# Rescheduling the third-piece gate, SiLU and scaling work of the last token tile across the Pool, Scalar and Vector engines

A Trainium2 kernel in raw Bass, reviewed for correctness before it was run.

## The reference

~~~python
import numpy as np
import jax
import jax.numpy as jnp
def _softmax(x, axis=-1):
    return jax.nn.softmax(x, axis=axis)
def _gelu(x):
    return jax.nn.gelu(x, approximate=True)
def _silu(x):
    return jax.nn.silu(x)
def _sigmoid(x):
    return jax.nn.sigmoid(x)
def _layernorm(x, axis=-1, eps=1e-05):
    m = jnp.mean(x, axis=axis, keepdims=True)
    v = jnp.var(x, axis=axis, keepdims=True)
    return (x - m) / jnp.sqrt(v + eps)
def _scatter_add(tgt, idx, src, axis=0):
    return tgt.at[idx].add(src)
def _segment_sum(src, seg, n):
    return jax.ops.segment_sum(src, seg, n)
kernel_name = 'mk_adaln_ffn_d1_seqx_r8_f404a4'
def setup_inputs(seed: int=0):
    np.random.seed(seed)
    _w = jnp.asarray
    def _rec_inputs():
        import jax
        import jax.numpy as jnp
        _rk = jax.random.key(seed)
        x = -0.000125 + 0.9999 * jax.random.normal(jax.random.fold_in(_rk, 1), (128, 32, 512), jnp.float32)
        _lenS = 32 - jax.random.randint(jax.random.fold_in(_rk, 7), (128,), 0, max(1, 32 // 4) + 1, jnp.int32)
        _lenS2 = 32 - jax.random.randint(jax.random.fold_in(_rk, 8), (128,), 0, max(1, 32 // 4) + 1, jnp.int32)
        cond_128 = 0.0061147 + 1.02565 * jax.random.normal(jax.random.fold_in(_rk, 11), (128, 128), jnp.float32)
        fside_S_0 = -0.022604 + 0.987366 * jax.random.normal(jax.random.fold_in(_rk, 12), (32,), jnp.float32)
        return (x, cond_128, fside_S_0)
    x, cond_128, fside_S_0 = _rec_inputs()
    def _L0_cond_setup():
        import jax, jax.numpy as jnp
        import numpy as np
        from jax import lax
        N, C_IN, L = (32, 32, 512)
        C_OUT, K, GROUPS = (32, 9, 4)
        C_DIM, PAD, STRIDE = (128, 4, 1)
        key = jax.random.key(seed)
        k1, k2, k3, k4, k5 = jax.random.split(key, 5)
        x = jax.random.normal(k1, (N, C_IN, L), dtype=jnp.float32)
        c = jax.random.normal(k2, (N, C_DIM), dtype=jnp.float32)
        weight = jax.random.normal(k3, (C_OUT, C_IN // GROUPS, K), dtype=jnp.float32)
        c_weight = jax.random.normal(k4, (C_OUT, C_DIM), dtype=jnp.float32)
        bias = jax.random.normal(k5, (C_OUT,), dtype=jnp.float32)
        return {'x': x, 'c': c, 'weight': weight, 'c_weight': c_weight, 'bias': bias}
    _L0_cond_all = _L0_cond_setup()
    _L0_cond_in = {k: v for k, v in _L0_cond_all.items() if k in ('weight', 'c_weight')}
    del _L0_cond_all
    def _L0_ffn_setup():
        import jax, jax.numpy as jnp
        import numpy as np
        HIDDEN = 512
        INTER = 1376
        B, S = (2, 256)
        QMAX = 127.0
        def fake_quant(t, axis):
            s = jnp.max(jnp.abs(t), axis=axis, keepdims=True) / QMAX
            s = jnp.maximum(s, 1e-08)
            q = jnp.clip(jnp.round(t / s), -QMAX - 1.0, QMAX) * s
            return t + jax.lax.stop_gradient(q - t)
        def qlinear(x, w):
            xq = fake_quant(x, axis=-1)
            wq = fake_quant(w, axis=1)
            return jnp.einsum('bsh,oh->bso', xq, wq)
        key = jax.random.key(seed)
        k0, k1, k2, k3 = jax.random.split(key, 4)
        x = jax.random.normal(k0, (B, S, HIDDEN), dtype=jnp.float32)
        sc_h = 1.0 / np.sqrt(HIDDEN)
        sc_i = 1.0 / np.sqrt(INTER)
        w_gate = jax.random.normal(k1, (INTER, HIDDEN), dtype=jnp.float32) * sc_h
        w_up = jax.random.normal(k2, (INTER, HIDDEN), dtype=jnp.float32) * sc_h
        w_down = jax.random.normal(k3, (HIDDEN, INTER), dtype=jnp.float32) * sc_i
        return {'x': x, 'w_gate': w_gate, 'w_up': w_up, 'w_down': w_down}
    _L0_ffn_all = _L0_ffn_setup()
    _L0_ffn_in = {k: v for k, v in _L0_ffn_all.items() if k in ('w_gate', 'w_up', 'w_down')}
    del _L0_ffn_all
    return {'x': x, 'cond_128': cond_128, 'fside_S_0': fside_S_0, 'L0_cond_weight': _L0_cond_in['weight'], 'L0_cond_c_weight': _L0_cond_in['c_weight'], 'L0_ffn_w_gate': _L0_ffn_in['w_gate'], 'L0_ffn_w_up': _L0_ffn_in['w_up'], 'L0_ffn_w_down': _L0_ffn_in['w_down']}
def reference(x, cond_128, fside_S_0, L0_cond_weight, L0_cond_c_weight, L0_ffn_w_gate, L0_ffn_w_up, L0_ffn_w_down):
    import jax
    import jax.numpy as jnp
    def _L0_cond_ref(x, c, weight, c_weight, bias):
        import jax, jax.numpy as jnp
        import numpy as np
        from jax import lax
        N, C_IN, L = (32, 32, 512)
        C_OUT, K, GROUPS = (32, 9, 4)
        C_DIM, PAD, STRIDE = (128, 4, 1)
        out = lax.conv_general_dilated(x, weight, window_strides=(STRIDE,), padding=[(PAD, PAD)], dimension_numbers=('NCH', 'OIH', 'NCH'), feature_group_count=GROUPS)
        ctx = jnp.einsum('nd,od->no', c, c_weight)
        out = out + ctx[:, :, None] + bias[None, :, None]
        return out
    def _L0_ffn_ref(x, w_gate, w_up, w_down):
        import jax, jax.numpy as jnp
        import numpy as np
        HIDDEN = 512
        INTER = 1376
        B, S = (2, 256)
        QMAX = 127.0
        def fake_quant(t, axis):
            s = jnp.max(jnp.abs(t), axis=axis, keepdims=True) / QMAX
            s = jnp.maximum(s, 1e-08)
            q = jnp.clip(jnp.round(t / s), -QMAX - 1.0, QMAX) * s
            return t + jax.lax.stop_gradient(q - t)
        def qlinear(x, w):
            xq = fake_quant(x, axis=-1)
            wq = fake_quant(w, axis=1)
            return jnp.einsum('bsh,oh->bso', xq, wq)
        gate = qlinear(x, w_gate)
        up = qlinear(x, w_up)
        h = jax.nn.silu(gate) * up
        return qlinear(h, w_down)
    x = x + _L0_ffn_ref(_L0_cond_ref(x, cond_128, L0_cond_weight, L0_cond_c_weight, fside_S_0), L0_ffn_w_gate, L0_ffn_w_up, L0_ffn_w_down)
    return x
_drawn_inputs = setup_inputs
def setup_inputs(seed=0):
    import zlib
    import numpy as np
    out = dict(_drawn_inputs(seed))
    spreads = {}
    factors = {}
    for name, (base, spread) in spreads.items():
        noise = np.random.default_rng([zlib.crc32(name.encode()), seed]).standard_normal(out[name].shape)
        drawn = base * np.exp(spread * noise) if base else spread * noise
        out[name] = jnp.asarray(drawn.astype(out[name].dtype))
    for name, factor in factors.items():
        out[name] = (out[name] * factor).astype(out[name].dtype)
    return out
~~~

## The kernel before

This version passed the check below.

Parts that the change does not touch are left out, as marked.

~~~python
from contextlib import ExitStack
import concourse.bass as bass
from concourse import mybir
ALU = mybir.AluOpType
ACT = mybir.ActivationFunctionType
F32 = mybir.dt.float32
BF16 = mybir.dt.bfloat16
I16 = mybir.dt.int16
AX_X = mybir.AxisListType.X
P = 128
QMAX = 127.0
SMALLEST_SCALE = 1e-8
MAGIC = 12582912.0
LOW = 0x4200
PAD = 4
STEP = 14
def adaln_ffn(nc, x, x_windows, cond_ctx_bias, taps_cut, w_gate_up, w_down, out):
    N, C, L = x.shape
    BLOCK = 4 * PAD
    CI = P // BLOCK
    GROUPS = C // CI
    INTER = w_gate_up.shape[0]
    assert N == P and CI == 8 and L == 512
    KT = L // P
    JT = -(-INTER // P)
    TAIL = INTER - (JT - 1) * P
    REACH = BLOCK + 2 * PAD
    SPAN = 512 // CI
    SPANS = L // SPAN
    PER_SPAN = SPAN // BLOCK
    LEAST = 2 * PAD
    LEFT = LEAST - 2 * PAD
    WIDTH = LEFT + REACH
    SLOTS = GROUPS * SPANS
    SHARED = STEP - LEAST
    WINDOWS = (SPAN - LEAST) // STEP + 1
    CUT_WIDTH = LEAST + 2 * SHARED
    SLAB = SPANS * WINDOWS * N
    assert x_windows.shape == (GROUPS, P, SPANS, WINDOWS * N) and STEP * (WINDOWS - 1) + BLOCK == SPAN + 2 * PAD
    assert taps_cut.shape == (P, GROUPS * CI * CUT_WIDTH)
    TPG = CI * P
    TILES = C
    PIECES = ((0, 512), (512, 512), (1024, INTER - 1024))
    NP = len(PIECES)
    HALF = L // 2
    H_BUFS, SG_BUFS, HQ_BUFS, HQT_BUFS, XO_BUFS, YQ_BUFS, WDQ_BUFS = 3, 2, 2, 6, 4, 4, 2
    LAG = 4
    LATE = 8
    W_SLOTS = 10
    LAST_BY_DVE = PIECES[2][0]
    FRONT = 8
    with ExitStack() as ctx:
        def sb(name, shape, dt=F32):
            return ctx.enter_context(nc.sbuf_tensor(name, shape, dt))
        def sem(name):
            return ctx.enter_context(nc.semaphore(name))
# ... lines 57 to 59 left out
        wd_scale_row = sb("wd_scale_row", [P, L])
        gu_scale_row = sb("gu_scale_row", [P, 2, INTER])
        sg_mem = sb("sg_mem", [P, SG_BUFS * INTER])
        slab0 = sb("slab0", [P, SLAB])
        slab1 = sb("slab1", [P, SLAB])
# ... lines 65 to 95 left out
        W_WORDS = 2 * L
        W_LOW = 6
# ... lines 98 to 103 left out
        W_LAST = hq_mem.shape[1] - INTER
        assert W_LAST >= W_WORDS * 5
        wd_in = [slab0[:, INTER * i:INTER * (i + 1)] for i in range(KT - 1)] + [hq_mem[:, W_LAST:]]
        HQ_WORDS = JT * P // 2
        assert 3 * INTER <= SLAB and WDQ_BUFS * HQ_WORDS <= XO_BUFS * L
        wdq = [xo_mem[:, b * HQ_WORDS:(b + 1) * HQ_WORDS].bitcast(BF16) for b in range(WDQ_BUFS)]
        h = [h_mem[:, b * INTER:(b + 1) * INTER] for b in range(H_BUFS)]
        sg = [sg_mem[:, b * INTER:(b + 1) * INTER] for b in range(SG_BUFS)]
        hq = [hq_mem[:, b * HQ_WORDS:(b + 1) * HQ_WORDS].bitcast(BF16) for b in range(HQ_BUFS)]
        hq_t = [hq_mem[:, b * HQ_WORDS:(b + 1) * HQ_WORDS].bitcast(BF16).rearrange("p (j n) -> p j n", n=P)
# ... lines 114 to 120 left out
        banks = [ctx.enter_context(nc.psum_tensor(f"bank{i}", [P, 512], F32)) for i in range(8)]
# ... lines 122 to 127 left out
        BY_ACT = [2, 3, 4, 5] + list(range(SPANS, 2 * SPANS + 2)) + [SLOTS - 1]
        BY_DVE = [q for q in range(SLOTS) if q not in BY_ACT]
        BY_DVE_LATE = min(q for q in BY_DVE if q >= 2 * SPANS)
# ... lines 131 to 172 left out
        gate_scaled = sem("gate_scaled")
        silu_done = sem("silu_done")
        silu_scaled = sem("silu_scaled")
        h_ready = sem("h_ready")
        h_max_ready = sem("h_max_ready")
# ... lines 178 to 195 left out
        ROW_PARTS = ((0, 4), (4, 8), (8, JT))
        XQ_USES = [("scales", 0, 0), ("scales", 0, 1), ("tokens", 0, 0), ("scales", 1, 0), ("scales", 1, 1),
                   ("scales", 2, 0), ("scales", 2, 1)]
        XQ_BANKS = [gate_bank[0], gate_bank[1], gate_bank[0], gate_bank[1], up_bank[1], down_bank[1], down_bank[0]]
        W_LATE = 6
        SCALED_BY_POOL = (2, 4, 6, JT - 1)
        BY_PE = 2
# ... lines 203 to 208 left out
        SPANS_AT = {0: [10], 1: [11], 2: [12, 13], 3: [14, 15]}
        SPANS_AT.update({5 + i: [16 + i] for i in range(SPANS)})
        SPANS_AT.update({17 + i: [24 + 2 * i, 25 + 2 * i] for i in range(SPANS // 2)})
        CHANNELS_AT = {0: [2, 3], 1: [4], 2: [5], 3: [6], 4: [7]}
        CHANNELS_AT.update({first + i: [c + 2 * i, c + 2 * i + 1]
                            for first, c in ((6, CI), (13, 2 * CI), (21, 3 * CI)) for i in range(CI // 2)})
        EARLY_CHANNELS_AT = {6: CHANNELS_AT.pop(6)}
        LOADS_AT = {4: [16, 17], 5: [18], 6: [19], 7: [20], 8: [21], 9: [22], 10: [23],
                    11: [24], 12: [25], 13: [26], 14: [27], 16: [28], 17: [29], 18: [30], 19: [31]}
        DOWN_AT = {-1: [0], 0: [1], 1: [2], 2: [3]}
        DOWN_ROW_AT = 3
        def down_at(i):
            return DOWN_AT.get(i, [])
        SHIFTS_AT = {1: [9], 2: [10, 11], 3: [12, 13], 4: [14, 15], 5: [16], 6: [17], 20: [31]}
        EARLY_FOLDS_AT = {6: [15]}
        FOLDS_AT = {3: [9], 4: [11], 5: [13]}
        FOLDS_AT.update({i: [q for q in at if q % 2] for i, at in SPANS_AT.items() if at[0] >= 2 * SPANS + 2 and at[-1] % 2})
        FOLDS_AT[7] = [2 * SPANS + 1]
        FOLDS_AT.pop(20)
# ... lines 228 to 358 left out
                store(i)
            for half in range(2):
                store_last(half)
            for b in range(XO_BUFS):
                sp.wait_ge(stored[b], 16 * ((TILES - LATE) // XO_BUFS))
            sp.wait_ge(late_stored, 16 * (LATE + 1))
        @block.gpsimd
        def _(pool):
            pool.memset(ident[:, :], 0.0).then_inc(ident_step, 1)
            pool.memset(ident_bf[:, :], 0.0).then_inc(ident_step, 1)
            pool.wait_ge(ident_step, 2)
            for m in (ident, ident_bf):
                pool.affine_select(out=m[:, :], in_=m[:, :], compare_op=ALU.not_equal, fill=1.0, base=0,
                                   pattern=[[-1, P]], channel_multiplier=1).then_inc(ident_step, 1)
            def scale_w(j, n):
                assert j in SCALED_BY_POOL
                r = rows(j)
                pool.wait_ge(gu_max_ready, j + n)
                pool.tensor_scalar(gu_scale[0:r, j:j + n, :], gu_max[0:r, j:j + n, :], 1.0 / QMAX, SMALLEST_SCALE,
                                   ALU.mult, ALU.max).then_inc(gu_scale_ready, n)
            def round_w(j):
                r = rows(j)
                pool.wait_ge(gu_inv_ready, j + 1)
                for m in range(2):
                    wj = w_in[j % W_SLOTS][0:r, m, :]
                    last = pool.tensor_scalar(wj, wj, gu_inv[0:r, j, m:m + 1], MAGIC + LOW, ALU.mult, ALU.add)
                last.then_inc(w_rounded, 1)
            def convert_down(o):
                pool.wait_ge(d_rounded, o + 1)
                if o >= WDQ_BUFS:
                    pool.wait_ge(wd_turned[o % WDQ_BUFS], 16 * (o // WDQ_BUFS))
                pool.tensor_scalar(wdq[o % WDQ_BUFS][:, 0:INTER], wd_in[o], -MAGIC, 1.0, ALU.add, ALU.mult)\
                    .then_inc(wdq_ready, 1)
            def convert_y(n):
                g, c = divmod(n, CI)
                pool.wait_ge(y_rounded, n + 1)
                if n >= BY_PE + YQ_BUFS:
                    pool.wait_ge(yq_turned[n % YQ_BUFS], 16 * ((n - BY_PE) // YQ_BUFS))
                pool.tensor_scalar(yq[:, n % YQ_BUFS, :], y[g][:, c, :], -MAGIC, 1.0, ALU.add, ALU.mult)\
                    .then_inc(yq_ready, 1)
            for b in range(WDQ_BUFS):
                pool.memset(wdq[b][:, INTER:JT * P], 0.0).then_inc(pad_zero, 1)
            def shift_span(q):
                g, i = divmod(q, SPANS)
                span = y[g][:, :, SPAN * i:SPAN * (i + 1)]
                pool.wait_ge(shift_ready, 1)
                pool.wait_ge(conv_copied, BY_ACT.index(q) + 1)
                pool.tensor_tensor(span, span, shift[:, CI * g:CI * (g + 1)].unsqueeze(2).broadcast_to([P, CI, SPAN]),
                                   ALU.add).then_inc(y_shifted, 1)
            round_w(0)
            round_w(1)
            scale_w(2, 2)
            shift_span(2)
            shift_span(3)
            round_w(2)
            shift_span(4)
            shift_span(5)
            scale_w(4, 2)
            for j in range(3, 6):
                round_w(j)
            scale_w(6, 1)
            for j in range(6, JT - 1):
                round_w(j)
            scale_w(JT - 1, 1)
            round_w(JT - 1)
            def scale_silu(i, p):
                at, n = PIECES[p]
                s = sg[i % SG_BUFS][:, at:at + n]
                if i == 0:
                    pool.wait_ge(xq_copied, use("scales", p, 1) + 1)
                pool.wait_ge(silu_done, NP * i + p + 1)
                pool.tensor_tensor(s, s, gu_scale_row[:, 1, at:at + n], ALU.mult).then_inc(silu_scaled, 1)
            def add_residual(i):
                if i < TILES - LATE:
                    pool.wait_ge(residual_in[i % XO_BUFS], 16 * (i // XO_BUFS + 1))
                else:
                    pool.wait_ge(late_residuals_in, 16)
                pool.wait_ge(down_scaled, i + 1)
                pool.tensor_tensor(xo_of(i), xo_of(i), down_out[:, i % 2, :], ALU.add).then_inc(out_ready, 1)
            for i in range(TILES):
                if i != 1:
                    scale_silu(i, 0)
                if i >= LAG + 1:
                    add_residual(i - LAG - 1)
                scale_silu(i, 1)
                if i == 0:
                    pool.wait_ge(w_turned, JT)
                    for b in range(HQ_BUFS):
                        pool.memset(hq[b][:, INTER:JT * P], 0.0).then_inc(pad_zero, 1)
                    shift_span(8)
                for o in down_at(i - 1):
                    convert_down(o)
                for n in EARLY_CHANNELS_AT.get(i, []):
                    convert_y(n)
                scale_silu(i, 2)
                if i == 0:
                    scale_silu(1, 0)
                for n in CHANNELS_AT.get(i, []):
                    convert_y(n)
                for q in SHIFTS_AT.get(i, []):
                    shift_span(q)
            for i in range(TILES - LAG - 1, TILES - 2):
                add_residual(i)
        @block.scalar
        def _(act):
            act.dma_start(small_sb[:, :], cond_ctx_bias).then_inc(small_in, 16)
            act.dma_start(toeplitz_cut[:, 0, :, :].rearrange("p c o -> p (c o)"), taps_cut[:, 0:CI * CUT_WIDTH]).then_inc(taps_in, 16)
            act.wait_ge(small_in, 16)
            act.activation(silu_trial[:, :], small_sb[:, 0:1], ACT.Silu)
            def copy_span(q):
                g, i = divmod(q, SPANS)
                if i == 0 and g == 2:
                    act.wait_ge(yq_ready, CI - BY_PE)
                    act.wait_ge(xq_turned, use("tokens", 0, 0) + 1)
                act.wait_ge(conv_done, q + 1)
                act.activation(y[g][:, :, SPAN * i:SPAN * (i + 1)],
                               conv_bank(q)[:, :].rearrange("p (c l) -> p c l", c=CI), ACT.Copy).then_inc(conv_copied, 1)
            def round_y(n):
                g, c = divmod(n, CI)
                yc = y[g][:, c, :]
                act.wait_ge(x_inv_ready, g + 1)
                act.activation(yc, yc, ACT.Copy, bias=MAGIC + (LOW if n < BY_PE else 0), scale=x_inv[:, n:n + 1])\
                    .then_inc(y_rounded, 1)
            def round_down(o):
                act.wait_ge(d_inv_ready, o + 1)
                act.activation(wd_in[o], wd_in[o], ACT.Copy, bias=MAGIC, scale=d_inv[:, o:o + 1])\
                    .then_inc(d_rounded, 1)
            def copy_gate_up(j):
                r = rows(j)
                act.wait_ge(w_turned, j + 1)
                src = w_bank_of(j)[:, :].bitcast(I16).rearrange("p (m k r) -> p m k r", m=2, k=KT)
                act.activation(wgu_t[:, :, :, P * j:P * j + r].rearrange("p m k r -> p (m k) r"),
                               src[:, :, :, 0:r].rearrange("p m k r -> p (m k) r"), ACT.Copy, bias=-float(LOW))\
                    .then_inc(w_copied, 1)
            def copy_xq(n):
                kind, part, m = XQ_USES[n]
                act.wait_ge(xq_turned, n + 1)
                bank = xq_bank_of(n)
                if kind == "scales":
                    first, last = P * ROW_PARTS[part][0], min(P * ROW_PARTS[part][1], INTER)
                    act.activation(gu_scale_row[:, m, first:last], bank[:, 0:last - first], ACT.Copy).then_inc(xq_copied, 1)
                else:
                    act.activation(xq_t[:, 0, :, 2 * P * m:2 * P * (m + 1)],
                                   bank[:, :].bitcast(I16).rearrange("p (k t) -> p k t", k=KT), ACT.Copy,
                                   bias=-float(LOW)).then_inc(xq_copied, 1)
            def copy_down_row():
                act.wait_ge(wd_row_turned, 1)
                act.activation(wd_scale_row[:, :], down_bank[1][:, :], ACT.Copy).then_inc(wd_row_copied, 1)
            copy_span(2)
            copy_span(3)
            copy_gate_up(0)
            copy_gate_up(1)
            copy_span(4)
            copy_span(5)
            copy_xq(0)
            copy_xq(1)
            copy_gate_up(2)
            copy_gate_up(3)
            round_y(0)
            round_y(1)
            copy_gate_up(4)
            copy_xq(2)
            copy_gate_up(5)
            copy_gate_up(6)
            copy_gate_up(7)
            copy_xq(3)
            def silu(i, p):
                at, n = PIECES[p]
                s = sg[i % SG_BUFS][:, at:at + n]
                act.wait_ge(gate_scaled, NP * i + p + 1)
                act.activation(s, s, ACT.Silu, scale=x_scale[:, i:i + 1]).then_inc(silu_done, 1)
            def round_h(i):
                hi = h[i % H_BUFS][:, LAST_BY_DVE if i == TILES - 1 else 0:]
                act.wait_ge(h_inv_ready, i + 1)
                act.activation(hi, hi, ACT.Copy, bias=MAGIC, scale=h_inv[:, i:i + 1]).then_inc(h_rounded, 1)
            def convert_h(i):
                act.wait_ge(h_rounded, i + 1)
                if i >= HQ_BUFS:
                    act.wait_ge(hq_turned[(i - HQ_BUFS) % HQT_BUFS], 16 * ((i - HQ_BUFS) // HQT_BUFS + 1))
                first = LAST_BY_DVE if i == TILES - 1 else 0
                act.activation(hq[i % HQ_BUFS][:, first:INTER], h[i % H_BUFS][:, first:], ACT.Copy, bias=-MAGIC)\
                    .then_inc(hq_ready, 1)
            silu(0, 0)
            copy_xq(4)
            copy_span(8)
            copy_gate_up(8)
            silu(0, 1)
            copy_gate_up(9)
            copy_span(9)
            copy_gate_up(10)
            copy_xq(5)
            for o in down_at(-1):
                round_down(o)
            copy_xq(6)
            for i in range(TILES):
                if i > 1:
                    silu(i, 0)
                if i:
                    silu(i, 1)
                if i == DOWN_ROW_AT + 1:
                    copy_down_row()
                for o in down_at(i - 1) if i else []:
                    round_down(o)
                if i == TILES - 1:
                    silu(i, 2)
                if i:
                    round_h(i - 1)
                for n in EARLY_CHANNELS_AT.get(i, []):
                    round_y(n)
                if i < TILES - 1:
                    silu(i, 2)
                if i == 0:
                    silu(1, 0)
                if i == GROUP_3_AT:
                    convert_h(i - 1)
                for n in CHANNELS_AT.get(i, []):
                    round_y(n)
                for q in SPANS_AT.get(i, []):
                    if q in BY_ACT:
                        copy_span(q)
                if i and i != GROUP_3_AT:
                    convert_h(i - 1)
            round_h(TILES - 1)
            convert_h(TILES - 1)
        @block.vector
        def _(dve):
            def scale_of(top, scale, top_ready, scale_ready, n):
                dve.wait_ge(top_ready, n)
                dve.tensor_scalar(scale, top, 1.0 / QMAX, SMALLEST_SCALE, ALU.mult, ALU.max).then_inc(scale_ready, 1)
            def inverse_of(scale, inv, scale_ready, inv_ready, n):
                dve.wait_ge(scale_ready, n)
                dve.reciprocal(inv, scale).then_inc(inv_ready, 1)
            def weights_top(j):
                r = rows(j)
                dve.wait_ge(w_tile_in[j % W_SLOTS], 16 * (j // W_SLOTS + 1))
                dve.tensor_reduce(gu_max[0:r, j, :], w_in[j % W_SLOTS][0:r, :, :], AX_X, ALU.max,
                                  apply_absolute_value=True).then_inc(gu_max_ready, 1)
            def weights_scale(j, n):
                assert j not in SCALED_BY_POOL
                r = rows(j)
                dve.wait_ge(gu_max_ready, j + n)
                dve.tensor_scalar(gu_scale[0:r, j:j + n, :], gu_max[0:r, j:j + n, :], 1.0 / QMAX, SMALLEST_SCALE,
                                  ALU.mult, ALU.max).then_inc(gu_scale_ready, n)
            def weights_inverse(j, n):
                r = rows(j)
                dve.wait_ge(gu_scale_ready, j + n)
                dve.reciprocal(gu_inv[0:r, j:j + n, :], gu_scale[0:r, j:j + n, :]).then_inc(gu_inv_ready, n)
            def weights_down(o):
                dve.wait_ge(wd_tile_in[o], 16)
                dve.tensor_reduce(d_max[:, o:o + 1], wd_in[o], AX_X, ALU.max,
                                  apply_absolute_value=True).then_inc(d_max_ready, 1)
                scale_of(d_max[:, o:o + 1], d_scale[:, o:o + 1], d_max_ready, d_scale_ready, o + 1)
                inverse_of(d_scale[:, o:o + 1], d_inv[:, o:o + 1], d_scale_ready, d_inv_ready, o + 1)
            def add_shift(q):
                g, i = divmod(q, SPANS)
                if q == BY_DVE_LATE or (i == 0 and g == 3):
                    dve.wait_ge(yq_ready, CI * (1 if g == 2 else 3) - BY_PE)
                    dve.wait_ge(xq_turned, use("tokens", 0, 0) + 1)
                dve.wait_ge(conv_done, q + 1)
                dve.tensor_tensor(y[g][:, :, SPAN * i:SPAN * (i + 1)],
                                  conv_bank(q)[:, :].rearrange("p (c l) -> p c l", c=CI),
                                  shift[:, CI * g:CI * (g + 1)].unsqueeze(2).broadcast_to([P, CI, SPAN]),
                                  ALU.add).then_inc(y_ready, 1)
            def fold_y(q):
                g, i = divmod(q, SPANS)
                if q in BY_ACT:
                    dve.wait_ge(y_shifted, BY_ACT.index(q) + 1)
                else:
                    dve.wait_ge(y_ready, BY_DVE.index(q) + 1)
                dve.tensor_reduce(y_part[:, g % 2, :, i // 2:i // 2 + 1], y[g][:, :, SPAN * (i - 1):SPAN * (i + 1)],
                                  AX_X, ALU.max, apply_absolute_value=True).then_inc(y_part_ready, 1)
            def group_top(g):
                dve.wait_ge(y_part_ready, SPANS // 2 * (g + 1))
                dve.tensor_reduce(y_max[:, g % 2, :], y_part[:, g % 2, :, :], AX_X, ALU.max).then_inc(y_max_ready, 1)
            def group_scale(g):
                scale_of(y_max[:, g % 2, :], x_scale[:, CI * g:CI * (g + 1)], y_max_ready, x_scale_ready, g + 1)
            def group_inverse(g):
                cols = slice(CI * g, CI * (g + 1))
                inverse_of(x_scale[:, cols], x_inv[:, cols], x_scale_ready, x_inv_ready, g + 1)
            weights_top(0)
            dve.wait_ge(small_in, 16)
            dve.wait_ge(ctx_done, 1)
            dve.tensor_tensor(shift[:, :], xq_bank[0][:, 0:C], small_sb[:, N + C:N + 2 * C],
                              ALU.add).then_inc(shift_ready, 1)
            weights_top(1)
            weights_scale(0, 2)
            weights_inverse(0, 2)
            weights_top(2)
            dve.wait_ge(shift_ready, 1)
            add_shift(0)
            add_shift(1)
            weights_top(3)
            fold_y(1)
            weights_inverse(2, 2)
            weights_top(4)
            fold_y(3)
            weights_top(5)
            fold_y(5)
            weights_inverse(4, 2)
            add_shift(6)
            add_shift(7)
            fold_y(7)
            group_top(0)
            group_scale(0)
            group_inverse(0)
            weights_top(6)
            weights_inverse(6, 1)
            weights_top(7)
            weights_scale(7, 1)
            weights_inverse(7, 1)
            weights_top(8)
            weights_top(9)
            weights_scale(8, 2)
            weights_inverse(8, 2)
            def scale_gate(i, p):
                at, n = PIECES[p]
                if i == 0:
                    dve.wait_ge(xq_copied, use("scales", p, 1) + 1)
                if i >= SG_BUFS:
                    dve.wait_ge(h_ready, NP * (i - SG_BUFS) + p + 1)
                dve.wait_ge(gate_done, NP * i + p + 1)
                dve.tensor_tensor(sg[i % SG_BUFS][:, at:at + n], gate_bank[(NP * i + p) % 2][:, 0:n], gu_scale_row[:, 0, at:at + n],
                                  ALU.mult).then_inc(gate_scaled, 1)
            def multiply_up(i, p):
                at, n = PIECES[p]
                if i >= H_BUFS:
                    dve.wait_ge(hq_ready, i - H_BUFS + 1)
                dve.wait_ge(up_done, NP * i + p + 1)
                dve.wait_ge(silu_scaled, NP * i + p + 1)
                dve.scalar_tensor_tensor(h[i % H_BUFS][:, at:at + n], up_bank[(NP * i + p) % 2][:, 0:n], x_scale[:, i:i + 1],
                                         sg[i % SG_BUFS][:, at:at + n], ALU.mult, ALU.mult).then_inc(h_ready, 1)
            def token_scales(i):
                one = slice(i, i + 1)
                dve.wait_ge(h_ready, NP * (i + 1))
                dve.tensor_reduce(h_max[:, one], h[i % H_BUFS], AX_X, ALU.max, apply_absolute_value=True)\
                    .then_inc(h_max_ready, 1)
                scale_of(h_max[:, one], h_scale[:, one], h_max_ready, h_scale_ready, i + 1)
                inverse_of(h_scale[:, one], h_inv[:, one], h_scale_ready, h_inv_ready, i + 1)
            def scale_down(i):
                if i == 0:
                    dve.wait_ge(wd_row_copied, 1)
                if i >= 2:
                    dve.wait_ge(out_ready, i - 1)
                dve.wait_ge(down_done, i + 1)
                dve.scalar_tensor_tensor(down_out[:, i % 2, :], down_bank_of(i)[:, :], h_scale[:, i:i + 1],
                                         wd_scale_row[:, :], ALU.mult, ALU.mult).then_inc(down_scaled, 1)
            def folds(spans):
                for q in spans:
                    fold_y(q)
                    if q % SPANS == SPANS - 1:
                        group_top(q // SPANS)
                        group_scale(q // SPANS)
                        group_inverse(q // SPANS)
            for i in range(TILES):
                scale_gate(i, 0)
                if i:
                    multiply_up(i - 1, 2)
                else:
                    weights_top(JT - 1)
                scale_gate(i, 1)
                if i == 0:
                    weights_inverse(JT - 1, 1)
                if i == TILES - 1:
                    scale_gate(i, 2)
                if i == 1:
                    multiply_up(i, 0)
                if i:
                    token_scales(i - 1)
                else:
                    for o in down_at(-1):
                        weights_down(o)
                folds(EARLY_FOLDS_AT.get(i, []))
                if i == 0:
                    for o in down_at(0):
                        weights_down(o)
                if i != 1:
                    multiply_up(i, 0)
                if i == 0:
                    multiply_up(i, 1)
                if LAG < i < TILES - 1:
                    scale_down(i - LAG)
                if i < TILES - 1:
                    scale_gate(i, 2)
                for q in SPANS_AT.get(i, []):
                    if q in BY_DVE:
                        add_shift(q)
                if i:
                    multiply_up(i, 1)
                folds(FOLDS_AT.get(i, []))
                if i == LAG:
                    scale_down(0)
                for o in down_at(i) if i else []:
                    weights_down(o)
            def last_quantize():
                i = TILES - 1
                hi = h[i % H_BUFS][:, 0:LAST_BY_DVE]
                dve.wait_ge(h_inv_ready, i + 1)
                dve.tensor_scalar(hi, hi, h_inv[:, i:i + 1], MAGIC, ALU.mult, ALU.add).then_inc(last_h_rounded, 1)
                dve.wait_ge(hq_turned[(i - HQ_BUFS) % HQT_BUFS], 16 * ((i - HQ_BUFS) // HQT_BUFS + 1))
                dve.wait_ge(last_h_rounded, 1)
                dve.tensor_scalar(hq[i % HQ_BUFS][:, 0:LAST_BY_DVE], hi, -MAGIC, 1.0, ALU.add, ALU.mult).then_inc(last_hq_ready, 1)
            multiply_up(TILES - 1, 2)
            token_scales(TILES - 1)
            last_quantize()
            for i in range(TILES - LAG - 1, TILES - 1):
                scale_down(i)
            def finish_last_but_one():
                i = TILES - 2
                dve.wait_ge(late_residuals_in, 16)
                dve.wait_ge(down_scaled, i + 1)
                dve.tensor_tensor(xo_of(i), xo_of(i), down_out[:, i % 2, :], ALU.add).then_inc(last_but_one_ready, 1)
            finish_last_but_one()
            def finish_last(half):
                i = TILES - 1
                cols = slice(HALF * half, HALF * (half + 1))
                part = sg[(i - 1) % SG_BUFS][:, cols]
                dve.wait_ge(last_down_done, half + 1)
                dve.scalar_tensor_tensor(part, gate_bank[half][:, 0:HALF], h_scale[:, i:i + 1],
                                         wd_scale_row[:, cols], ALU.mult, ALU.mult).then_inc(last_down_scaled, 1)
                dve.wait_ge(last_down_scaled, half + 1)
                dve.tensor_tensor(xo_of(i)[:, cols], xo_of(i)[:, cols], part, ALU.add).then_inc(last_ready, 1)
            for half in range(2):
                finish_last(half)
        @block.tensor
        def _(pe):
            def conv_span(q):
                g, i = divmod(q, SPANS)
                pe.wait_ge(span_in[q], 16)
                if i == 0 and g < 3:
                    pe.wait_ge((taps_in, taps_rest_in, taps_cut_in)[g], 16)
                if q >= 4:
                    conv_bank_free(pe, conv_before(q))
                out_span = conv_bank(q)[:, :].rearrange("p (c l) -> p c l", c=CI)
                for k in range(WINDOWS):
                    lo, hi = max(STEP * k - SHARED, 0), min(STEP * (k + 1), SPAN)
                    tap = 0 if k else SHARED
                    last = pe.matmul(out_span[:, :, lo:hi], span_windows(g, i)[:, k, :],
                                     toeplitz_cut[:, g, :, tap:tap + hi - lo],
                                     start=(k == 0), stop=(k == WINDOWS - 1), skip_group_check=True)
                last.then_inc(conv_done, 1)
            def turn_gate_up(j):
                r = rows(j)
                pe.wait_ge(w_rounded, j + 1)
                if W_LATE <= j < W_LATE + 2:
                    conv_bank_free(pe, FRONT - 2 + j - W_LATE)
                elif j >= 2:
                    pe.wait_ge(w_copied, j - 1)
                dst = halves(w_bank_of(j)).rearrange("p (m k r) -> p m k r", m=2, k=KT)
                for m in range(2):
                    for k in range(KT):
                        last = pe.transpose(dst[:, m, k, 0:r], low_half(w_in[j % W_SLOTS][0:r, m, P * k:P * (k + 1)]),
                                            ident_bf[0:r, 0:r])
                last.then_inc(w_turned, 1)
            def spread(bank, column, n):
                for t in range(n):
                    last = pe.transpose(bank[:, P * t:P * (t + 1)], column(t).broadcast_to([P, P]), ident[:, :])
                return last
            def turn_xq(n):
                kind, part, m = XQ_USES[n]
                if n >= use("scales", 2, 0):
                    pe.wait_ge(w_copied, JT - 1 + n - use("scales", 2, 0))
                elif xq_bank_of(n) is up_bank[1]:
                    pe.wait_ge(w_copied, W_LATE)
                elif n >= 2:
                    pe.wait_ge(xq_copied, n - 1)
                elif n == 0:
                    pe.wait_ge(shift_ready, 1)
                bank = xq_bank_of(n)
                if kind == "scales":
                    first, last = ROW_PARTS[part]
                    pe.wait_ge(gu_scale_ready, last)
                    for j in range(first, last):
                        r = rows(j)
                        turned = pe.transpose(bank[:, P * (j - first):P * (j - first) + r],
                                              gu_scale[0:r, j, m:m + 1].broadcast_to([r, P]), ident[0:r, 0:r])
                    turned.then_inc(xq_turned, 1)
                else:
                    pe.wait_ge(y_rounded, BY_PE)
                    dst = halves(bank).rearrange("p (k c n) -> p k c n", k=KT, c=2)
                    for k in range(KT):
                        for c in range(2):
                            last = pe.transpose(dst[:, k, c, :], low_half(y[0][:, c, P * k:P * (k + 1)]),
                                                ident_bf[:, :])
                    last.then_inc(xq_turned, 1)
            def turn_down_row():
                pe.wait_ge(d_scale_ready, KT)
                pe.wait_ge(xq_copied, use("scales", 2, 0) + 1)
                spread(down_bank[1], lambda t: d_scale[:, t:t + 1], KT).then_inc(wd_row_turned, 1)
            def run_empty(n):
                for _ in range(n):
                    pe.matmul(conv_bank(9)[:, 0:P], ident_bf[:, :], ident_bf[:, :], start=True, stop=True)
            pe.wait_ge(ident_step, 4)
            run_empty(24)
            pe.wait_ge(small_in, 16)
            pe.matmul(xq_bank[0][:, 0:C], small_sb[:, 0:N], small_sb[:, N:N + C], start=True, stop=True)\
                .then_inc(ctx_done, 1)
# ... lines 855 to 875 left out
            def gate_or_up(i, m, p):
                bank, done, free = ((gate_bank, gate_done, gate_scaled), (up_bank, up_done, h_ready))[m]
                at, cols = PIECES[p]
                n = NP * i + p
                if n >= 2:
                    pe.wait_ge(free, n - 1)
# ... lines 882 to 891 left out
                for k in range(KT):
                    last = pe.matmul(bank[n % 2][:, 0:cols], xq_t[:, g, k, P * c:P * (c + 1)],
                                     wgu_t[:, m, k, at:at + cols], start=(k == 0), stop=(k == KT - 1))
                last.then_inc(done, 1)
            def down(i):
# ... lines 897 to 946 left out
            def down_last(half):
                i = TILES - 1
                if half == 0:
                    pe.wait_ge(hq_turned[i % HQT_BUFS], 16 * (i // HQT_BUFS + 1))
                    pe.wait_ge(gate_scaled, NP * TILES)
                for j in range(JT):
                    r = rows(j)
# ... lines 954 to 958 left out
def kernel(x, cond_128, fside_S_0, L0_cond_weight, L0_cond_c_weight, L0_ffn_w_gate, L0_ffn_w_up, L0_ffn_w_down):
# ... lines 960 to 996 left out
    args = [nc.dram_tensor(n, a.shape, mybir.dt.from_np(a.dtype), kind="ExternalInput").ap() for n, a in arrays.items()]
    out = nc.dram_tensor("out", arrays["x"].shape, F32, kind="ExternalOutput").ap()
# ... lines 999 to 1002 left out
~~~

## The change

The change shortens the tail of the kernel around the last token tile. On the Scalar and Vector engines, the previous tile's row scales and rounding now come before the last tile's third gate piece. The up-weight scaling of the last tile's third SiLU piece moves from Pool to the Vector engine, which multiplies it by the up projection immediately afterwards. The `silu_scaled` count is kept whole by having the Vector engine wait for Pool's increments before it adds the final one.

~~~diff
--- before.py
+++ after.py
@@ -449,9 +449,10 @@
                 for o in down_at(i - 1):
                     convert_down(o)
                 for n in EARLY_CHANNELS_AT.get(i, []):
                     convert_y(n)
-                scale_silu(i, 2)
+                if i < TILES - 1:
+                    scale_silu(i, 2)
                 if i == 0:
                     scale_silu(1, 0)
                 for n in CHANNELS_AT.get(i, []):
                     convert_y(n)
@@ -558,12 +559,12 @@
                 if i == DOWN_ROW_AT + 1:
                     copy_down_row()
                 for o in down_at(i - 1) if i else []:
                     round_down(o)
+                if i:
+                    round_h(i - 1)
                 if i == TILES - 1:
                     silu(i, 2)
-                if i:
-                    round_h(i - 1)
                 for n in EARLY_CHANNELS_AT.get(i, []):
                     round_y(n)
                 if i < TILES - 1:
                     silu(i, 2)
@@ -717,14 +718,14 @@
                     weights_top(JT - 1)
                 scale_gate(i, 1)
                 if i == 0:
                     weights_inverse(JT - 1, 1)
-                if i == TILES - 1:
-                    scale_gate(i, 2)
                 if i == 1:
                     multiply_up(i, 0)
                 if i:
                     token_scales(i - 1)
+                if i == TILES - 1:
+                    scale_gate(i, 2)
                 else:
                     for o in down_at(-1):
                         weights_down(o)
                 folds(EARLY_FOLDS_AT.get(i, []))
@@ -756,8 +757,15 @@
                 dve.tensor_scalar(hi, hi, h_inv[:, i:i + 1], MAGIC, ALU.mult, ALU.add).then_inc(last_h_rounded, 1)
                 dve.wait_ge(hq_turned[(i - HQ_BUFS) % HQT_BUFS], 16 * ((i - HQ_BUFS) // HQT_BUFS + 1))
                 dve.wait_ge(last_h_rounded, 1)
                 dve.tensor_scalar(hq[i % HQ_BUFS][:, 0:LAST_BY_DVE], hi, -MAGIC, 1.0, ALU.add, ALU.mult).then_inc(last_hq_ready, 1)
+            def last_scale_silu():
+                at, n = PIECES[NP - 1]
+                s = sg[(TILES - 1) % SG_BUFS][:, at:at + n]
+                dve.wait_ge(silu_done, NP * TILES)
+                dve.wait_ge(silu_scaled, NP * TILES - 1)
+                dve.tensor_tensor(s, s, gu_scale_row[:, 1, at:at + n], ALU.mult).then_inc(silu_scaled, 1)
+            last_scale_silu()
             multiply_up(TILES - 1, 2)
             token_scales(TILES - 1)
             last_quantize()
             for i in range(TILES - LAG - 1, TILES - 1):
~~~

## The check

The check is the build for the chip, then a run in the instruction-level simulator with its race detector on. The run must end, and the outputs must be finite and agree with the reference within bounds. The ways it can end:

A. it passes
B. a data race: two accesses to the same memory (SBUF, PSUM or DRAM) that nothing orders, a PSUM bank conflict among them
C. a semaphore race: a wait that different increments can meet, or an increment or clear that is not ordered with a wait and can change what the wait sees
D. deadlock or hang: instructions wait on each other for ever, whether the build finds the cycle, the simulator stops, or the run times out
E. NaN or inf turns up in an output or on the way
F. wrong values: finite, but they differ from the reference by more than the check allows
G. a read of memory that was never written or still holds another tile's data, or an access out of bounds
H. the build refuses the kernel: no space, an operand or instruction that the hardware rules do not allow, or a check of the builder such as low-precision accumulation
I. the chip stops the program with an error

## The review, before the run

**Least trusted: the `else` in the Vector loop.**
- Before, `else: for o in down_at(-1): weights_down(o)` belonged to `if i:`, so it ran only at i = 0.
- The diff moves `if i == TILES - 1: scale_gate(i, 2)` between `token_scales(i - 1)` and that `else`. The `else` now belongs to `if i == TILES - 1`.
- `DOWN_AT[-1]` is `[0]`, so `weights_down(0)` runs for i = 0..30. That is 31 calls instead of one.

**Counts on `d_max_ready`, `d_scale_ready` and `d_inv_ready`.**
- Trip 0: o=0 gives 1, o=1 gives 2. Both are right.
- Trip 1: the repeated o=0 raises the count to 3, and o=2 at the end of the trip raises it to 4.
- Trip 2: o=0 gives 5, o=3 gives 6.
- The waits still ask for `o + 1`.

**Trip 1, step by step.**
- The repeated `tensor_reduce` writes `d_max[:, 0:1]`. Then `scale_of` does `dve.wait_ge(top_ready, n)` with n = 1.
- The count has been 2 since trip 0, so this wait does not cover the new reduction. The `tensor_scalar` reads `d_max[:, 0:1]` with no wait on its writer.
- `inverse_of` has the same gap on `d_scale[:, 0:1]`: it waits for 1 on a count already at 2.
- The VectorE page of the Trainium skill says program order and the drain do not make a same-engine read-after-write safe. The rest of this kernel waits on its own semaphores for that reason, for example `dve.wait_ge(last_h_rounded, 1)`.
- For o=2, the wait for 3 is met by the repeated o=0, so `d_max[:, 2:3]` is read without waiting for its first write.

**Further damage later.**
- `turn_down_row` waits `d_scale_ready >= KT` = 4. That is now reached in trip 1, before `weights_down(3)` in trip 2 writes column 3.
- By trip 1, `wd_in[0]` already holds values rounded around MAGIC. The recomputed scale would be about 12582912/127 ≈ 99,000, which would spoil `wd_scale_row`.
- `wd_in[0]` lies in `slab0`. Loads for spans 16 onward (`LOADS_AT`) start at tile 4 and probably refill that slab. The old ordering did not expect Vector reads there. The load code is not shown.

**`wd_in[0]` itself at trip 1: ordered.** Pool's `convert_down(0)` waits on `d_rounded` and precedes `scale_silu(0, 2)`. `multiply_up(0, 2)` waits for that through `silu_scaled >= 3`, so Scalar's in-place rounding is finished before the second reduction reads.

**The intended move, checked.**
- `silu_scaled`: Pool now gives 3·32 − 1 = 95. `last_scale_silu` waits for 95 and adds the 96th, which `multiply_up(31, 2)` needs. The two incrementing engines are ordered.
- `sg[1]` third piece: the Scalar write comes before the Vector in-place multiply through `silu_done >= 96`. The following `multiply_up` waits on the Vector engine's own increment.
- `gu_scale_row[:, 1, ...]` was filled long before, and earlier waits cover it.
- `finish_last` uses `sg[0]`, so it does not collide with `sg[1]`.
- Gate PSUM: `scale_gate(31, 2)` still runs once. It gives `gate_scaled` = 96 before `down_last` reuses the banks.

**Deadlock.**
- Scalar's `round_h(30)` now precedes `silu(31, 2)`. It needs `h_inv_ready >= 31`.
- Vector's `token_scales(30)` gives that before `scale_gate(31, 2)`, and it needs only `multiply_up(30, 2)`, earlier in trip 31.
- Pool's `add_residual(26)` needs `down_scaled >= 27`, reached in trip 30.
- There is no cycle, and the extra increments only release `wait_ge` early.

**Shapes, dtypes and build.** The new `tensor_tensor` has the same [128, 352] fp32 SBUF operands that Pool used. Nothing here should be refused.

The first fault is the unsynchronised `d_max`/`d_scale` read in trip 1. Wrong or NaN down scales would follow if nothing reported it.

Chances: A 2%, B 81%, C 6%, D 1%, E 3%, F 4%, G 2%, H 1%, I 0%.

Forecast: B

## The result

The version failed with a data race.

~~~text
RaceCondition: Single-core race (core 0)
READ(d_max) without proper synchronization with prior op WRITE(d_max) which is DVE instruction #52, but this READ is only synchronized with DVE instructions through #50.
Prior Instruction I-1480 : DVE TensorReduce wait:S[wd_tile_in0]>=16 out=[dt.float32@d_max_set:[[4, 128], [1, 1]]] in=[dt.float32@slab0_set:[[5120, 128], [1, 1376]]] op=AluOpType.max axis=AxisListType.X apply_absolute_value=True  update:S[d_max_ready]++1
Current Instruction I-1482 : DVE TensorScalarPtr wait:S[d_max_ready]>=1 out=[dt.float32@d_scale_set:[[4, 128], [1, 1]]] in=[dt.float32@d_max_set:[[4, 128], [1, 1]], 0.007874015748031496, 0.00000001] op0=AluOpType.mult reverse0=False op1=AluOpType.max reverse1=False apply_transpose=False is_tensor_scalar_addr=False is_scalar_tensor_tensor=False is_tensor_tensor_scan=False negate_second_output=False  update:S[d_scale_ready]++1
~~~

## The repair

A later version passed the same check. Against the failing version:

~~~diff
--- before.py
+++ after.py
@@ -167,18 +167,19 @@
         wd_turned = [sem(f"wd_turned{b}") for b in range(WDQ_BUFS)]
         wd_row_turned = sem("wd_row_turned")
         wd_row_copied = sem("wd_row_copied")
         pad_zero = sem("pad_zero")
         gate_done = sem("gate_done")
         up_done = sem("up_done")
         gate_scaled = sem("gate_scaled")
         silu_done = sem("silu_done")
         silu_scaled = sem("silu_scaled")
+        last_silu_scaled = sem("last_silu_scaled")
         h_ready = sem("h_ready")
         h_max_ready = sem("h_max_ready")
         h_scale_ready = sem("h_scale_ready")
         h_inv_ready = sem("h_inv_ready")
         last_h_rounded = sem("last_h_rounded")
         last_hq_ready = sem("last_hq_ready")
         last_but_one_ready = sem("last_but_one_ready")
         last_ready = sem("last_ready")
         h_rounded = sem("h_rounded")
@@ -679,19 +680,22 @@
                     dve.wait_ge(h_ready, NP * (i - SG_BUFS) + p + 1)
                 dve.wait_ge(gate_done, NP * i + p + 1)
                 dve.tensor_tensor(sg[i % SG_BUFS][:, at:at + n], gate_bank[(NP * i + p) % 2][:, 0:n], gu_scale_row[:, 0, at:at + n],
                                   ALU.mult).then_inc(gate_scaled, 1)
             def multiply_up(i, p):
                 at, n = PIECES[p]
                 if i >= H_BUFS:
                     dve.wait_ge(hq_ready, i - H_BUFS + 1)
                 dve.wait_ge(up_done, NP * i + p + 1)
-                dve.wait_ge(silu_scaled, NP * i + p + 1)
+                if i == TILES - 1 and p == NP - 1:
+                    dve.wait_ge(last_silu_scaled, 1)
+                else:
+                    dve.wait_ge(silu_scaled, NP * i + p + 1)
                 dve.scalar_tensor_tensor(h[i % H_BUFS][:, at:at + n], up_bank[(NP * i + p) % 2][:, 0:n], x_scale[:, i:i + 1],
                                          sg[i % SG_BUFS][:, at:at + n], ALU.mult, ALU.mult).then_inc(h_ready, 1)
             def token_scales(i):
                 one = slice(i, i + 1)
                 dve.wait_ge(h_ready, NP * (i + 1))
                 dve.tensor_reduce(h_max[:, one], h[i % H_BUFS], AX_X, ALU.max, apply_absolute_value=True)\
                     .then_inc(h_max_ready, 1)
                 scale_of(h_max[:, one], h_scale[:, one], h_max_ready, h_scale_ready, i + 1)
                 inverse_of(h_scale[:, one], h_inv[:, one], h_scale_ready, h_inv_ready, i + 1)
@@ -719,19 +723,19 @@
                 scale_gate(i, 1)
                 if i == 0:
                     weights_inverse(JT - 1, 1)
                 if i == 1:
                     multiply_up(i, 0)
                 if i:
                     token_scales(i - 1)
                 if i == TILES - 1:
                     scale_gate(i, 2)
-                else:
+                if i == 0:
                     for o in down_at(-1):
                         weights_down(o)
                 folds(EARLY_FOLDS_AT.get(i, []))
                 if i == 0:
                     for o in down_at(0):
                         weights_down(o)
                 if i != 1:
                     multiply_up(i, 0)
                 if i == 0:
@@ -756,20 +760,19 @@
                 dve.wait_ge(h_inv_ready, i + 1)
                 dve.tensor_scalar(hi, hi, h_inv[:, i:i + 1], MAGIC, ALU.mult, ALU.add).then_inc(last_h_rounded, 1)
                 dve.wait_ge(hq_turned[(i - HQ_BUFS) % HQT_BUFS], 16 * ((i - HQ_BUFS) // HQT_BUFS + 1))
                 dve.wait_ge(last_h_rounded, 1)
                 dve.tensor_scalar(hq[i % HQ_BUFS][:, 0:LAST_BY_DVE], hi, -MAGIC, 1.0, ALU.add, ALU.mult).then_inc(last_hq_ready, 1)
             def last_scale_silu():
                 at, n = PIECES[NP - 1]
                 s = sg[(TILES - 1) % SG_BUFS][:, at:at + n]
                 dve.wait_ge(silu_done, NP * TILES)
-                dve.wait_ge(silu_scaled, NP * TILES - 1)
-                dve.tensor_tensor(s, s, gu_scale_row[:, 1, at:at + n], ALU.mult).then_inc(silu_scaled, 1)
+                dve.tensor_tensor(s, s, gu_scale_row[:, 1, at:at + n], ALU.mult).then_inc(last_silu_scaled, 1)
             last_scale_silu()
             multiply_up(TILES - 1, 2)
             token_scales(TILES - 1)
             last_quantize()
             for i in range(TILES - LAG - 1, TILES - 1):
                 scale_down(i)
             def finish_last_but_one():
                 i = TILES - 2
                 dve.wait_ge(late_residuals_in, 16)
~~~

## Which parts matter

Each of these was run through the same check:

- only the part of the repair at lines 176 to 176 (from `h_ready = sem("h_ready")`) of the failing version: failed with a data race, as before
- only the part of the repair at lines 728 to 728 (from `else:`) of the failing version: passed the check

## Why

**The fault.** Before the change, `else: for o in down_at(-1): weights_down(o)` closed `if i:`, so it ran at i = 0 only. The change inserts `if i == TILES - 1: scale_gate(i, 2)` between `token_scales(i - 1)` and that `else:`. The `else:` then closes the new `if`. `DOWN_AT[-1]` is `[0]`, so `weights_down(0)` runs for i = 0 to 30.

**How the message arises.** `weights_down` waits on absolute counts, `o + 1`, and those hold only if each `o` runs once and in order. In trip 0, o = 0 and o = 1 raise `d_max_ready` to 2. In trip 1 the repeated `tensor_reduce` writes `d_max[:, 0:1]` again. The `tensor_scalar` in `scale_of` then waits `d_max_ready >= 1`, which the first call met long before. Nothing makes it wait for the new write.

The instruction numbers agree. Counting Vector compute instructions from 1:

- 31 come before the loop.
- 13 fall in trip 0 (32 to 44).
- In trip 1, `scale_gate(1, 0)`, `multiply_up(0, 2)`, `scale_gate(1, 1)` and `multiply_up(1, 0)` are 45 to 48.
- `token_scales(0)` is 49 to 51.
- The repeated reduction is 52.

The reciprocal, 51, waits on `h_scale_ready`, which orders the engine after 50. Instruction 52 itself waits only for the load, `S[wd_tile_in0]>=16`. The next read is therefore "only synchronized with DVE instructions through #50", one trip after the first legitimate call.

**The repair.** Replacing `else:` by `if i == 0:` passed the check alone. It is a cure: the 30 extra calls disappear, and every count equals `o + 1` again. Raising the wait numbers instead would remove this message but leave a wrong computation (not run). By trip 1, `wd_in[0]` holds values rounded around `MAGIC`. Pool's `convert_down(0)`, which waits on `d_rounded`, precedes `scale_silu(0, 2)`, and `multiply_up(0, 2)` waits for that. The recomputed scale would be about 12582912/127, or 99,000.

The rest of the repair gives the last SiLU scaling its own semaphore, `last_silu_scaled`. It has no part in this fault. The declaration alone failed as before. The `else:` line alone passed with Pool adding 95 increments to `silu_scaled` and the Vector engine adding the 96th behind its wait for 95. The edits in `multiply_up` and `last_scale_silu` were not run without the `else:` line.

**Not settled.** The message reports one race. Where `turn_down_row` sits on the tensor engine is in omitted lines. Its wait for `d_scale_ready` at 4 would be met in trip 1, before column 3 is written in trip 2, but no run shows it reading wrong columns. Whether later loads into `slab0` collide with the repeated reductions is also unknown.

## On a chip

It would very probably do harm: the VectorE page of the Trainium skill reports that a Vector instruction can read stale what the previous one wrote when no semaphore orders them, though its measured cases differ in form from this one. In trip 1 a stale read of `d_max[:, 0:1]` would return the first maximum, which is still the right one; a read that sees the new maximum overwrites `d_scale[:, 0:1]` from already rounded weights. For o = 2 the wait for 3 is already met by the repeated call, so `d_max[:, 2:3]` can be read before its first write. Such wrong values can reach the row that scales the down projection, but no chip run is shown.

## The review in hindsight

The review named the cause and chose the right letter. The deciding step was re-reading block structure after the diff: "The `else` now belongs to `if i == TILES - 1`." It then turned this into numbers, 31 calls instead of one and a count "at 2 since trip 0" against a wait for 1. The tool's message shows exactly that wait, and counting Vector instructions puts the reported write in trip 1, as the review said.

It also cleared the intended move of the last scaling onto the Vector engine, with 95 increments and then the 96th. The run with only the `else:` line repaired confirms this. No real flaw stands out: its remarks on later loads into `slab0` were marked as resting on code not shown.

## What to carry to other kernels

When a change moves an `if` inside a long chain of conditionals, check which `if` each following `else:` now closes, and list the trips on which its body runs. Code that waits on an absolute count such as `o + 1` relies on each call happening once and in order. A repeated call finds its own wait already met and reads without waiting for its writer. On the Vector engine program order does not make up for that, as the Trainium skill's VectorE page states.
